# A change to a kernel

A Trainium2 kernel in Tile for eight cores. Each change is traced through the code before it is run; then its result is given, and at the end why.

## The inputs

The reference program's inputs, by name, type and shape, before any split over the cores:

~~~text
x: bfloat16 [2708, 512]
adj: bfloat16 [2708, 2708]
L1_gnn_Wks: bfloat16 [8, 512, 64]
L1_gnn_Wqs: bfloat16 [8, 512, 64]
L1_gnn_Wvs: bfloat16 [8, 512, 64]
L1_gnn_Wo: bfloat16 [8, 64, 512]
L2_gnn_W1: bfloat16 [512, 512]
L2_gnn_b1: bfloat16 [512]
L2_gnn_W3: bfloat16 [512, 512]
L2_gnn_b3: bfloat16 [512]
L2_gnn_Wf: bfloat16 [512, 512]
L2_gnn_bf: bfloat16 [512]
L3_gnn_W: bfloat16 [512, 512]
L3_gnn_b: bfloat16 [512]
~~~

## The kernel

This version passes the check below.

~~~python
from concourse import mybir
import concourse.bass as bass
from concourse.masks import make_identity
A = mybir.ActivationFunctionType
O = mybir.AluOpType
X = mybir.AxisListType
BF = mybir.dt.bfloat16
F32 = mybir.dt.float32
N = 2708
D = 512
P = 113
T3 = 3
R = 339
NC = 8
W2 = NC * R
G = NC * P
GRP = [list(range(8))]
ET = mybir.EngineType
SUM_MIN, SUM_MAX = 1e-30, 1e30
SYNC = mybir.DependencyInfo(mybir.DependencyClass.Sync, mybir.DependencyReason.DATA)
def input_shard_spec():
    return {}
def kernel(tc, ins, outs):
    with tc.sbuf_pool(name="sb", bufs=1) as sb, tc.psum_pool(name="ps", bufs=2) as pp:
        with tc.manual_schedule(engines={ET.PE, ET.Activation, ET.DVE, ET.Pool}):
            good, redo = body(tc, ins, outs, sb, pp)
        with tc.If(good < P):
            redo()
def body(tc, ins, outs, sb, pp):
    nc = tc.nc
    out = outs[0]
    x, adj = ins["x"], ins["adj"]
    pid_s = nc.sync.partition_id()
    start_s = nc.sync.snap((pid_s >> 1) * 677 + (pid_s % 2) * 338).with_bounds(min_val=0, max_val=N - R)
    pid_v = nc.vector.partition_id()
    xo = sb.tile([P, T3, D], BF, name="xo")
    adjn = sb.tile([P, T3, W2], BF, name="adjn", tag="big")
    nc.sync.dma_start(out=xo[:], in_=x[bass.ds(start_s, R), :].rearrange("(t p) f -> p t f", p=P))
    for t in range(T3):
        nc.gpsimd.memset(adjn[:, t, :].rearrange("p (k c) -> p k c", k=4)[:, :, R : R + 1], 0.0)
    for t in range(T3):
        rows = adj[bass.ds(start_s + t * P, P), :].rearrange("p (k c) -> p k c", k=4)
        dst = adjn[:, t, :].rearrange("p (k c) -> p k c", k=4)
        nc.sync.dma_start(out=dst[:, :, 0:R], in_=rows[:, :, 0:R])
        nc.sync.dma_start(out=dst[:, :, R + 1 : 2 * R], in_=rows[:, :, R : 2 * R - 1])
    ones = sb.tile([128, 512], BF, name="ones")
    nc.vector.memset(ones[:], 1.0)
    ident = sb.tile([128, 128], BF, name="ident")
    make_identity(nc, ident[:])
    mhalf = sb.tile([P, 8], F32, name="mhalf")
    nc.vector.memset(mhalf[:], -0.5)
    act0 = sb.tile([P, 8], F32, name="act0")
    nc.scalar.activation(act0[:], mhalf[:], A.Exp)
    def s_tile():
        return pp.tile([128, 2, 512], F32, name="s_ps", tag="s")
    def m_tile(k, shape=None, dt=F32):
        return pp.tile(shape or [128, 512], dt, name=f"m{k}_ps", tag=f"m{k}", bufs=1)
    def c_tile(shape=None, dt=F32):
        return pp.tile(shape or [128, 512], dt, name="c_ps", tag="c")
    warm = m_tile(0)
    def keep_warm(n, first=False):
        for i in range(n):
            nc.tensor.matmul(warm[:, 8:512], ones[:, 0:128], ones[:, 0:504], start=first and i == 0, stop=True, skip_group_check=True)
    keep_warm(14, True)
    h = sb.tile([P, T3, D], BF, name="h")
    mv = sb.tile([P, T3, 2], F32, name="mv")
    rstd = sb.tile([P, T3, 2], F32, name="rstd")
    def ln_stats(src, t):
        st = sb.tile([P, 6], F32, name="st", tag="st", bufs=3)
        nc.vector.bn_stats(st[:], src[:, t, :])
        nc.vector.bn_aggr(mv[:, t, :], st[:])
        nc.gpsimd.tensor_scalar(mv[:, t, 1:2], mv[:, t, 1:2], 1e-5, None, O.add)
        nc.gpsimd.tensor_tensor(rstd[:, t, 0:1], mv[:, t, 1:2], mhalf[:, 0:1], O.pow)
        nc.gpsimd.tensor_scalar(rstd[:, t, 1:2], mv[:, t, 0:1], rstd[:, t, 0:1], -1.0, O.mult, O.mult)
    def ln_act(src, t):
        return nc.scalar.activation(h[:, t, :], src[:, t, :], A.Relu, bias=rstd[:, t, 1:2], scale=rstd[:, t, 0:1])
    def send(cc, k, dst, src, repeat="R p f -> S p R f"):
        inc = cc.remote_dma_broadcast_einops(dst, src, remote_sem=cc.sems[k], repeat=repeat)
        cc.wait_inc(cc.sems[k], inc, acquire=[dst])
    g1 = sb.tile([P, NC, T3, D], BF, name="g1")
    g2 = sb.tile([P, NC, T3, 528], BF, name="g2")
    g2y = g2[:, :, :, 0:D]
    vall = g2[:].rearrange("p r t (j c) -> p r t j c", j=4)
    maskn = sb.tile([P, T3, W2], BF, name="maskn")
    incT = sb.tile([P, 24, T3, 114], BF, name="incT")
    adjT = sb.tile([P, 24, T3, 114], BF, name="adjT")
    cnt = sb.tile([P, T3], F32, name="cnt")
    sv = sb.tile([P, T3], F32, name="sv")
    rdeg0 = sb.tile([P, T3], F32, name="rdeg0")
    dsv = sb.tile([P, T3, P], BF, name="dsv")
    def count(t):
        nc.vector.tensor_scalar(maskn[:, t, :], adjn[:, t, :], 0.0, 0.0, O.is_gt, O.add, accum_out=cnt[:, t : t + 1])
        nc.gpsimd.tensor_scalar(sv[:, t : t + 1], cnt[:, t : t + 1], 1e-24, None, O.max)
        nc.gpsimd.tensor_tensor(sv[:, t : t + 1], sv[:, t : t + 1], mhalf[:, 0:1], O.pow)
        nc.vector.tensor_scalar(dsv[:, t, :], ident[:P, :P], sv[:, t : t + 1], None, O.mult)
    slots = {}
    def tr_evict(k, dstT, eng):
        q, g = k // 3, k % 3
        tl = slots[k]
        cp = nc.scalar.copy if eng == "A" else nc.vector.tensor_copy
        if k % 3 < 2:
            d = dstT[:, 8 * g : 8 * g + 8, q, 0:P].rearrange("p (a b) c -> p a b c", a=2)
            cp(d, tl[:P, :, 0 : 4 * P].rearrange("p a (b c) -> p a b c", b=4))
        else:
            for a in range(2):
                cp(dstT[:, 8 * g + 4 * a : 8 * g + 4 * a + 4, q, 0:P], tl[a][:P, 0 : 4 * P].rearrange("p (b c) -> p b c", b=4))
    def tr_mm(k, with_mask):
        q, g = k // 3, k % 3
        tl = slots[k]
        for i in range(8):
            c0 = (8 * g + i) * P
            bank = tl[:, i // 4, :] if k % 3 < 2 else tl[i // 4]
            o = bank[:P, (i % 4) * P : (i % 4 + 1) * P]
            if with_mask:
                nc.tensor.matmul(o, maskn[:, q, c0 : c0 + P], dsv[:, q, :], start=False, stop=True, skip_group_check=True)
            else:
                nc.tensor.matmul(o, adjn[:, q, c0 : c0 + P], ident[:P, :P], start=(i % 4 == 0), stop=True, skip_group_check=True)
    def tr_adj(k, eng):
        slots[k] = s_tile() if k % 3 < 2 else [c_tile(), c_tile()]
        tr_mm(k, False)
        tr_evict(k, adjT, eng)
    def tr_inc(k, eng):
        tr_mm(k, True)
        tr_evict(k, incT, eng)
    def degree(q):
        for m in range(24):
            nc.tensor.matmul(warm[:P, q : q + 1], incT[:, m, q, 0:P], ones[:P, 0:1], start=False, stop=(m == 23), skip_group_check=True)
        nc.vector.reciprocal(rdeg0[:, q : q + 1], warm[:P, q : q + 1])
    vx = sb.tile([P, T3, 4, 132], BF, name="vx")
    def startup(first_h):
        last = [first_h(0)]
        count(0)
        tr_adj(0, "A")
        tr_adj(1, "A")
        last.append(first_h(1))
        keep_warm(6)
        tr_inc(0, "D")
        tr_adj(2, "A")
        last.append(first_h(2))
        lasts.extend(last)
        count(1)
        nc.gpsimd.memset(vx[:], 1.0)
        tr_inc(1, "A")
        tr_adj(3, "A")
        tr_inc(2, "D")
        count(2)
        keep_warm(2)
        tr_adj(4, "A")
        tr_inc(3, "A")
        tr_adj(5, "D")
        degree(0)
    lasts = []
    with tc.collective(replica_groups=GRP, shared_outs=[g1[:]], sems=3) as cc:
        for t in range(T3):
            ln_stats(xo, t)
        def first_h(t):
            a = ln_act(xo, t)
            send(cc, t, g1[:, :, t, :], h[:, t, :])
            return a
        startup(first_h)
    def wdma(out_, in_, after):
        d = nc.sync.dma_start(out=out_, in_=in_)
        tc.add_manual_dep(d.ins, after.ins.name, SYNC, reason="loads behind the gathers")
    def load_wh(name, ap):
        w = sb.tile([128, 4, NC, 64], BF, name=name)
        for c in range(4):
            wdma(w[:, c], ap[:, c * 128 : (c + 1) * 128, :].rearrange("h p k -> p h k"), last_h)
        return w
    last_h = lasts[-1]
    wk = load_wh("wk", ins["L1_gnn_Wks"])
    wq = load_wh("wq", ins["L1_gnn_Wqs"])
    wv = load_wh("wv", ins["L1_gnn_Wvs"])
    def late_weights(after):
        bvec = sb.tile([128, 2, 4], BF, name="bvec")
        brow = sb.tile([1, 2, D], BF, name="brow")
        b13 = sb.tile([128, 2, 4], F32, name="b13")
        ws = []
        aps = (
            ("wo", ins["L1_gnn_Wo"].rearrange("h k f -> (h k) f")),
            ("w1", ins["L2_gnn_W1"]), ("w3", ins["L2_gnn_W3"]), ("wf", ins["L2_gnn_Wf"]), ("wl", ins["L3_gnn_W"]),
        )
        for i, (name, ap) in enumerate(aps):
            w = sb.tile([128, 4, D], BF, name=name)
            wdma(w[:], ap.rearrange("(c p) f -> p c f", p=128), after)
            ws.append(w)
            if i == 0:
                wdma(bvec[:, 0, :], ins["L2_gnn_b1"].rearrange("(c p) -> p c", p=128), after)
                wdma(bvec[:, 1, :], ins["L2_gnn_b3"].rearrange("(c p) -> p c", p=128), after)
                wdma(brow[:, 0, :], ins["L2_gnn_bf"].rearrange("(o f) -> o f", o=1), after)
                wdma(brow[:, 1, :], ins["L3_gnn_b"].rearrange("(o f) -> o f", o=1), after)
        return ws, bvec, brow, b13
    mrow = sb.tile([P, T3], F32, name="mrow")
    zrow = sb.tile([P, T3], F32, name="zrow")
    dm = sb.tile([P, T3, P], BF, name="dm")
    dz = sb.tile([P, T3, P], BF, name="dz")
    mb = sb.tile([128, R], BF, name="mb")
    zb = sb.tile([128, R], BF, name="zb")
    junk = g2[:].rearrange("p r t f -> p (r t f)")
    f0 = junk[:, 0 : W2 // 2]
    f1 = junk[:, W2 // 2 : W2 // 2 + 3 * (W2 // 4)].rearrange("p (t c) -> p t c", t=3)
    def tie_rows(part):
        hw = W2 // 4
        if part < 3:
            nc.vector.tensor_tensor(f0, adjn[:, part, 0 : W2 // 2], adjn[:, part, W2 // 2 :], O.max)
            nc.vector.tensor_tensor(f1[:, part, :], f0[:, 0:hw], f0[:, hw:], O.max)
        else:
            nc.vector.tensor_tensor(f1[:, :, 0:339], f1[:, :, 0:339], f1[:, :, 339:678], O.max)
            nc.vector.tensor_tensor(f1[:, :, 0:169], f1[:, :, 0:169], f1[:, :, 170:339], O.max)
            nc.vector.tensor_reduce(mrow[:], f1[:, :, 0:170], X.X, O.max)
            nc.vector.tensor_scalar(mrow[:], mrow[:], 1.0, None, O.max)
            nc.vector.tensor_scalar(zrow[:], mrow[:], 1.0, None, O.is_equal)
            for t in range(T3):
                nc.vector.tensor_scalar(dm[:, t, :], ident[:P, :P], mrow[:, t : t + 1], None, O.mult)
                nc.vector.tensor_scalar(dz[:, t, :], ident[:P, :P], zrow[:, t : t + 1], None, O.mult)
    def tie_bcast():
        pm = m_tile(0)
        for t in range(T3):
            nc.tensor.matmul(pm[:, t * P : (t + 1) * P], ones[:P, 0:128], dm[:, t, :], start=(t == 0), stop=True, skip_group_check=True)
        nc.vector.tensor_copy(mb[:], pm[:, :R])
        nc.vector.tensor_scalar(zb[:], mb[:], 1.0, None, O.is_equal)
    tT = maskn[:].rearrange("p t f -> p (t f)").rearrange("p (q t r c) -> p q t r c", q=3, t=3, r=8)
    adv = adjT[:].rearrange("p (r t) q c -> p r t q c", t=3)
    def tie_mask(q, t):
        nc.vector.tensor_tensor(
            tT[:, q, t], adv[:, :, t, q, 0:P], mb[:P, q * P : (q + 1) * P].unsqueeze(1).to_broadcast([P, 8, P]), O.is_equal
        )
        if t == q:
            flat = tT[:, q, q].rearrange("p r c -> p (r c)")
            blk = flat[:, bass.ds(nc.vector.snap(pid_v * P), P)]
            nc.vector.tensor_tensor(blk, blk, dz[:, q, :], O.max)
    x1 = sb.tile([P, T3, D], F32, name="x1")
    kT = sb.tile([128, T3, 4, P], BF, name="kT")
    qT = sb.tile([128, T3, 4, P], BF, name="qT")
    kall = sb.tile([128, T3, 4, G], BF, name="kall", tag="big")
    def rows_T(src, k):
        pt = m_tile(k, [128, 4, 256], BF)
        hT = sb.tile([128, 4, P], BF, name="hT", tag="hT", bufs=2)
        for c in range(4):
            nc.tensor.matmul(pt[:, c, 0:P], src[:, c * 128 : (c + 1) * 128], ident[:P, :P], is_transpose=True, start=True, stop=True)
        nc.vector.tensor_copy(hT[:], pt[:, :, 0:P])
        return hT
    def l0_part(ps, q, a, b):
        for i in range(a, b):
            t, r = i // 8, i % 8
            nc.tensor.matmul(ps[:P, :], incT[:, r * 3 + t, q, 0:P], g1[:, r, t, :], start=(i == 0), stop=(i == 23))
    x1_keep = nc.dram_tensor("x1_keep", [P, T3, D], F32).ap()
    def l0_fin(ps, q):
        nc.vector.scalar_tensor_tensor(x1[:, q, :], ps[:P, :], rdeg0[:, q : q + 1], xo[:, q, :], O.mult, O.add)
        nc.sync.dma_start(out=x1_keep[:, q, :], in_=x1[:, q, :])
        ln_stats(x1, q)
    def proj_T(w, hT, k, done):
        pk = m_tile(k)
        for j in range(4):
            for c in range(4):
                nc.tensor.matmul(
                    pk[:, j * P : (j + 1) * P], w[:, c, 2 * j : 2 * j + 2, :].rearrange("p h k -> p (h k)"), hT[:, c, :],
                    start=(c == 0 and j == 0), stop=(c == 3), skip_group_check=True,
                )
            if j == 1:
                yield
        done(pk[:, 0 : 4 * P].rearrange("p (j q) -> p j q", j=4))
        yield
    def project(cc, q, ks, with_z=True):
        hT = rows_T(h[:, q, :], ks[0])
        yield
        def k_done(pk):
            (nc.vector.tensor_copy if q else nc.scalar.copy)(kT[:, q], pk)
            send(cc, 2 * q, kall[:, q].rearrange("p j (r c) -> p j r c", r=8), kT[:, q], "R p j f -> S p j R f")
        yield from proj_T(wk, hT, ks[1], k_done)
        pv = m_tile(ks[2])
        for c in range(4):
            nc.tensor.matmul(pv[:P, :], hT[:, c, :], wv[:, c].rearrange("p h k -> p (h k)"), start=(c == 0), stop=(c == 3))
            if c == 1:
                yield
        nc.vector.tensor_copy(
            vx[:, q, :, 0:130].rearrange("p j (h k) -> p j h k", h=2)[:, :, :, 0:64],
            pv[:P, :].rearrange("p (j h k) -> p j h k", j=4, h=2),
        )
        send(cc, 2 * q + 1, g2[:, :, q, :], vx[:, q].rearrange("p j c -> p (j c)"))
        yield
        def q_done(pq):
            if not with_z:
                nc.vector.tensor_copy(qT[:, q], pq)
                return
            nc.vector.tensor_tensor(qT[:, q], pq, zb[:, q * P : (q + 1) * P].unsqueeze(1).to_broadcast([128, 4, P]), O.mult)
        yield from proj_T(wq, hT, ks[3], q_done)
    def run(g, n):
        for _ in range(n):
            next(g)
    NE = 5
    HW = 4 * P
    em = [sb.tile([P, 2 * HW + 16], BF, name=f"em{i}") for i in range(NE)]
    for i in range(NE):
        nc.gpsimd.memset(em[i][:, 2 * HW :], 0.0)
    units = [(q, t, j, hf) for q in range(T3) for t in range(T3) for j in range(4) for hf in range(2)]
    sps, accs = {}, {}
    def qk(u):
        if u >= len(units):
            return
        q, t, j, hf = units[u]
        sp = sps[u] = s_tile()
        for i in range(4):
            r = hf * 4 + i
            for hh in range(2):
                nc.tensor.matmul(
                    sp[:P, hh, i * P : (i + 1) * P],
                    kall[hh * 64 : hh * 64 + 64, t, j, r * P : (r + 1) * P], qT[hh * 64 : hh * 64 + 64, q, j, :],
                    start=(i == 0), stop=True, skip_group_check=True,
                )
    def soft(u):
        q, t, j, hf = units[u]
        e = sb.tile([P, 2, HW], BF, name="e", tag="e", bufs=3)
        m = em[u % NE]
        a = nc.scalar.activation(e[:], sps.pop(u)[:P, :, 0:HW], A.Exp, scale=0.125)
        mask = tT[:, q, t, hf * 4 : hf * 4 + 4, :].rearrange("p r c -> p (r c)").unsqueeze(1).to_broadcast([P, 2, HW])
        nc.vector.tensor_tensor(m[:, 0 : 2 * HW].rearrange("p (a b) -> p a b", a=2), e[:], mask, O.mult)
        return a
    def av(u):
        q, t, j, hf = units[u]
        if q not in accs:
            accs[q] = [c_tile(), c_tile()]
        for hh in range(2):
            a = accs[q][(2 * j + hh) // 4]
            col = ((2 * j + hh) % 4) * 65
            for i in range(4):
                nc.tensor.matmul(
                    a[:, col : col + 65], em[u % NE][:, hh * HW + i * P : hh * HW + i * P + 128], vall[:, hf * 4 + i, t, j, hh * 65 : hh * 65 + 65],
                    start=(t == 0 and col == 0 and hf == 0 and i == 0), stop=(t == 2 and hf == 1 and i == 3), skip_group_check=True,
                )
    rec = sb.tile([P, T3, NC], F32, name="rec")
    def attn_out(cc, q, on_act):
        oq = sb.tile([P, NC, 64], BF, name="oq", tag="oq", bufs=1)
        for i in range(2):
            v = accs[q][i][:P, 0:260].rearrange("p (h k) -> p h k", h=4)
            r = rec[:, q, 4 * i : 4 * i + 4]
            nc.vector.reciprocal(r, v[:, :, 64])
            nc.vector.tensor_tensor(oq[:, 4 * i : 4 * i + 4], v[:, :, 0:64], r.unsqueeze(2).to_broadcast([P, 4, 64]), O.mult)
        yield
        yield
        oT = rows_T(oq[:].rearrange("p h k -> p (h k)"), 0)
        yield
        yield
        po = m_tile(1)
        for j in range(4):
            nc.tensor.matmul(po[:P, :], oT[:, j, :], wo[:, j, :], start=(j == 0), stop=(j == 3))
            if j == 1:
                yield
        yield
        nc.vector.tensor_tensor(x1[:, q, :], po[:P, :], x1[:, q, :], O.add)
        yield
        yield
        ln_stats(x1, q)
        yield
        yield
        if on_act:
            ln_act(x1, q)
        else:
            hp = sb.tile([P, D], BF, name="hp", tag="hp", bufs=1)
            nc.vector.tensor_scalar(hp[:], x1[:, q, :], rstd[:, q, 0:1], rstd[:, q, 1:2], O.mult, O.add)
            yield
            nc.vector.tensor_scalar(h[:, q, :], hp[:], 0.0, None, O.max)
        if cc is not None:
            send(cc, q, g1[:, :, q, :], h[:, q, :])
    def step(u):
        a = soft(u)
        qk(u + 2)
        if u > 0:
            av(u - 1)
        return a
    acc0 = m_tile(1)
    tr_inc(4, "A")
    l0_part(acc0, 0, 0, 4)
    tie_rows(0)
    tr_adj(6, "A")
    l0_part(acc0, 0, 4, 8)
    tr_inc(5, "D")
    tr_adj(7, "A")
    l0_part(acc0, 0, 8, 12)
    degree(1)
    tie_rows(1)
    tr_inc(6, "A")
    tr_adj(8, "A")
    l0_part(acc0, 0, 12, 18)
    tr_inc(7, "D")
    l0_part(acc0, 0, 18, 24)
    tr_inc(8, "A")
    l0_fin(acc0, 0)
    tie_rows(2)
    tie_rows(3)
    acc1 = c_tile()
    l0_part(acc1, 1, 0, 8)
    degree(2)
    l0_part(acc1, 1, 8, 11)
    ln_act(x1, 0)
    with tc.collective(replica_groups=GRP, shared_outs=[kall[:], g2[:]], sems=6) as cc:
        pr0 = project(cc, 0, (1, 0, 1, 0))
        run(pr0, 1)
        l0_part(acc1, 1, 11, 14)
        run(pr0, 2)
        l0_part(acc1, 1, 14, 16)
        run(pr0, 2)
        l0_part(acc1, 1, 16, 18)
        tie_bcast()
        l0_part(acc1, 1, 18, 20)
        run(pr0, 2)
        l0_part(acc1, 1, 20, 24)
        l0_fin(acc1, 1)
        tie_mask(0, 0)
        acc2 = m_tile(1)
        l0_part(acc2, 2, 0, 16)
        tie_mask(0, 1)
        ln_act(x1, 1)
        pr1 = project(cc, 1, (0, 0, 0, 0))
        run(pr1, 1)
        l0_part(acc2, 2, 16, 18)
        run(pr1, 2)
        l0_part(acc2, 2, 18, 21)
        run(pr1, 2)
        l0_part(acc2, 2, 21, 24)
        tie_mask(0, 2)
        l0_fin(acc2, 2)
        qk(0)
        qk(1)
        pr2 = project(cc, 2, (0, 1, 0, 1))
        for u in range(12):
            a = step(u)
            if u == 4:
                ln_act(x1, 2)
            if u >= 5 and u < 10:
                run(pr2, 1)
            if u >= 10:
                run(pr1, 1)
    with tc.collective(replica_groups=GRP, shared_outs=[g1[:]], sems=3) as cc:
        hooks = []
        for u in range(12, len(units)):
            a = step(u)
            if u == 16:
                (wo, w1, w3, wf, wl), bvec, brow, b13 = late_weights(a)
            if u % 24 == 0:
                hooks.append(attn_out(cc, u // 24 - 1, False))
            for g in hooks:
                next(g, None)
            if u in (41, 43):
                run(pr2, 1)
            if u in (15, 17, 19, 37, 39, 45):
                k = (15, 17, 19, 37, 39, 45).index(u)
                tie_mask(1 + k // 3, k % 3)
            if u == 47:
                nc.vector.tensor_copy(b13[:], bvec[:])
        av(len(units) - 1)
        for _ in attn_out(cc, 2, True):
            pass
    ORDER = [(0, 0), (1, 0), (2, 0), (0, 1), (0, 2), (1, 1), (1, 2), (2, 1), (2, 2)]
    def agg(gsrc, aT, chain, pre=()):
        p2 = [s_tile(), s_tile()]
        tgt = [p2[0][:, 0, :], p2[0][:, 1, :], p2[1][:, 0, :], p2[1][:, 1, :]]
        live = list(pre)
        for q, t in ORDER:
            for half in range(2):
                for r in range(4 * half, 4 * half + 4):
                    for f in range(4):
                        nc.tensor.matmul(
                            tgt[f][:, q * P : (q + 1) * P], gsrc[:, r, t, f * 128 : (f + 1) * 128], aT[:, r * 3 + t, q, 0:P],
                            start=(q == 0 and t == 0 and r == 0), stop=(t == 2 and r == 7), skip_group_check=True,
                        )
                for g in live:
                    next(g, None)
            if t == 2:
                live.append(chain(q, [tg[:, q * P : (q + 1) * P] for tg in tgt], [b[:, :, q * P : (q + 1) * P] for b in p2]))
                next(live[-1])
        for _ in range(12):
            for g in live:
                next(g, None)
    def ev4(tgt, bias=None, pair=None):
        g = sb.tile([128, 4, P], BF, name="gT", tag="gT", bufs=2)
        if bias is None:
            nc.vector.tensor_copy(g[:, 0:2, :], pair[0])
            nc.scalar.copy(g[:, 2:4, :], pair[1])
            return g
        for f in range(4):
            if f % 2:
                nc.scalar.activation(g[:, f, :], tgt[f], A.Relu, bias=b13[:, bias, f : f + 1])
            else:
                nc.vector.tensor_scalar(g[:, f, :], tgt[f], b13[:, bias, f : f + 1], 0.0, O.add, O.max)
        return g
    def rows_mm(g, w, k, extra=()):
        py = m_tile(k)
        for c in range(4):
            nc.tensor.matmul(py[:P, :], g[:, c, :], w[:, c, :], start=(c == 0), stop=(c == 3 and not extra))
        for i, (l, r) in enumerate(extra):
            nc.tensor.matmul(py[:P, :], l, r, start=False, stop=(i == len(extra) - 1))
        return py[:P, :]
    ccol = sb.tile([P, 25], F32, name="ccol")
    call = sb.tile([P, NC, 25], F32, name="call")
    safe = sb.tile([P, 2, T3 * NC], F32, name="safe")
    safeb = sb.tile([P, 1], BF, name="safeb")
    nsafe = sb.tile([1, 1], mybir.dt.int32, name="nsafe")
    csum = sb.tile([P, 24], F32, name="csum")
    rdeg = sb.tile([P, T3], F32, name="rdeg")
    flg = sb.tile([P, 2], F32, name="flg")
    dup = sb.tile([P, 1], F32, name="dup")
    bb = sb.tile([P, D], BF, name="bb")
    cdr = sb.tile([P, T3], F32, name="cdr")
    nc.gpsimd.memset(flg[:, 0:1], 0.0)
    nc.gpsimd.memset(flg[:, 1:2], -1.0)
    def mask_step(i):
        for m in range(3 * i, 3 * i + 3):
            nc.vector.tensor_scalar(incT[:, m, :, 0:P], adjT[:, m, :, 0:P], 0.0, 0.0, O.not_equal, O.add, accum_out=ccol[:, m : m + 1])
    rsum = maskn[:, 0:2, :].rearrange("p t f -> p (t f)")[:, 0 : 12 * R]
    def degrees():
        for i in range(8):
            mask_step(i)
            yield
        nc.vector.tensor_copy(dup[:], flg[:, bass.ds(nc.vector.snap(pid_v % 2), 1)])
        nc.vector.scalar_tensor_tensor(ccol[:, 0:24], incT[:, :, 0, 0], dup[:], ccol[:, 0:24], O.mult, O.add)
        flat = rec[:].rearrange("p q h -> p (q h)")
        nc.vector.tensor_scalar(safe[:, 0, :], flat, SUM_MIN, None, O.is_ge)
        nc.vector.tensor_scalar(safe[:, 1, :], flat, SUM_MAX, None, O.is_le)
        nc.vector.tensor_reduce(ccol[:, 24:25], safe[:].rearrange("p a b -> p (a b)"), X.X, O.min)
        t1 = rsum[:].rearrange("p (m c) -> p m c", m=12)
        for i in range(4):
            nc.vector.tensor_tensor(t1[:, 3 * i : 3 * i + 3].rearrange("p m (q c) -> p m q c", q=3), incT[:, 3 * i : 3 * i + 3, :, 0:P], incT[:, 12 + 3 * i : 15 + 3 * i, :, 0:P], O.add)
            if i % 2:
                yield
        nc.vector.tensor_tensor(t1[:, 0:6], t1[:, 0:6], t1[:, 6:12], O.add)
        yield
        nc.vector.tensor_tensor(t1[:, 0:3], t1[:, 0:3], t1[:, 3:6], O.add)
        nc.vector.tensor_tensor(t1[:, 0], t1[:, 0], t1[:, 1], O.add)
        nc.vector.tensor_tensor(t1[:, 0], t1[:, 0], t1[:, 2], O.add)
        yield
    def phase1(pre=()):
        with tc.collective(replica_groups=GRP, shared_outs=[g2[:]], sems=3) as cc:
            def conv1(q, tgt, pair):
                g = ev4(tgt, pair=pair)
                yield
                ph = c_tile()
                for f in range(4):
                    for c in range(4):
                        nc.tensor.matmul(ph[:, f * P : (f + 1) * P], w1[:, c, f * 128 : (f + 1) * 128], g[:, c, :], start=(c == 0 and f == 0), stop=(c == 3), skip_group_check=True)
                hr = ev4([ph[:, f * P : (f + 1) * P] for f in range(4)], 0)
                yield
                py = rows_mm(hr, w3, q % 2)
                nc.scalar.copy(h[:, q, :], py)
                send(cc, q, g2[:, :, q, 0:D], h[:, q, :])
            agg(g1, adjT, conv1, pre)
    phase1([degrees()])
    def phase2(first):
        outs_ = [g1[:], call[:]] if first else [g1[:]]
        with tc.collective(replica_groups=GRP, shared_outs=outs_, sems=4 if first else 3) as cc:
            def conv2(q, tgt, pair):
                g = ev4(tgt, 1)
                yield
                py = rows_mm(g, wf, q % 2, [(ones[0:1, :P], brow[:, 0, :])])
                th = sb.tile([P, D], F32, name="th", tag="th", bufs=1)
                nc.scalar.activation(th[:], py, A.Tanh)
                nc.vector.tensor_tensor(x1[:, q, :], x1[:, q, :], th[:], O.add)
                ln_stats(x1, q)
                yield
                yield
                yield
                ln_act(x1, q)
                send(cc, q, g1[:, :, q, :], h[:, q, :])
            if first:
                send(cc, 3, call[:], ccol[:])
            agg(g2y, adjT, conv2)
    phase2(True)
    ov = out[:, :].rearrange("(k c) f -> c k f", k=4)
    def scales():
        own = sb.tile([P, T3], F32, name="own")
        pr = c_tile()
        nc.tensor.matmul(pr[:P, :], ones[0:1, :P], brow[:, 1, :], start=True, stop=True)
        nc.vector.tensor_copy(bb[:], pr[:P, :])
        yield
        pr = c_tile()
        for q in range(T3):
            nc.tensor.matmul(pr[:P, q : q + 1], rsum[:, q * P : (q + 1) * P], ones[:P, 0:1], start=(q == 0), stop=True, skip_group_check=True)
        yield
        nc.vector.tensor_reduce(csum[:], call[:, :, 0:24].rearrange("p r m -> p m r"), X.X, O.add)
        yield
        nc.vector.memset(own[:], 0.0)
        nc.vector.tensor_scalar(own[0:1, 0:1], dup[0:1, :], -1.0, None, O.mult)
        nc.vector.tensor_tensor(rdeg[:], csum[:, bass.ds(nc.vector.snap(pid_v * 3), 3)], own[:], O.add)
        nc.vector.reciprocal(rdeg[:], rdeg[:])
        yield
        nc.vector.tensor_tensor(cdr[:], pr[:P, 0:T3], rdeg[:], O.mult)
        nc.vector.tensor_reduce(safeb[:], call[:, :, 24], X.X, O.min)
        yield
        pn = m_tile(0)
        nc.tensor.matmul(pn[0:1, 0:1], safeb[:], ones[:P, 0:1], start=True, stop=True)
        yield
        nc.vector.tensor_copy(nsafe[:], pn[0:1, 0:1])
        for q in range(T3):
            yield
            nc.vector.scalar_tensor_tensor(x1[:, q, :], bb[:], cdr[:, q : q + 1], x1[:, q, :], O.mult, O.add)
    def add_bias():
        for q in range(T3):
            nc.vector.scalar_tensor_tensor(x1[:, q, :], bb[:], cdr[:, q : q + 1], x1[:, q, :], O.mult, O.add)
            yield
    def phase3(pre):
        with tc.collective(replica_groups=GRP, shared_outs=[g2[:]], sems=3) as cc:
            def final(q, tgt, pair):
                g = ev4(tgt, pair=pair)
                yield
                py = rows_mm(g, wl, q % 2)
                nc.vector.scalar_tensor_tensor(h[:, q, :], py, rdeg[:, q : q + 1], x1[:, q, :], O.mult, O.add)
                send(cc, q, g2[:, :, q, 0:D], h[:, q, :])
                nc.sync.dma_start(out=ov[q * P : (q + 1) * P], in_=g2[:, 0:8:2, q, 0:D])
                lo = 1 if q == 0 else 0
                (nc.scalar if q == 2 else nc.sync).dma_start(out=ov[338 + q * P + lo : 338 + (q + 1) * P], in_=g2[lo:, 1:8:2, q, 0:D])
            agg(g1, incT, final, [pre])
    phase3(scales())
    good = nc.values_load(nsafe[0:1, 0:1], min_val=0, max_val=P)
    def redo():
        nc.sync.dma_start(out=x1[:], in_=x1_keep[:])
        with tc.collective(replica_groups=GRP, shared_outs=[kall[:], g2[:]], sems=6) as cc:
            for q in range(T3):
                ln_stats(x1, q)
                ln_act(x1, q)
                for _ in project(cc, q, (0, 1, 0, 1), with_z=False):
                    pass
        adq, ex = maskn[:, 0, :], maskn[:, 1, :]
        exT = maskn[:, 2, :].rearrange("p (m c) -> p m c", m=24)
        scr = g1[:].rearrange("p r t f -> p (r t f)").bitcast(F32)
        bias, sc = scr[:, 0:W2], scr[:, W2 : 2 * W2]
        mx = sb.tile([P, 2], F32, name="mx")
        for q in range(T3):
            rows = adj[bass.ds(start_s + q * P, P), :].rearrange("p (k c) -> p k c", k=4)
            dst = adq.rearrange("p (k c) -> p k c", k=4)
            nc.gpsimd.memset(dst[:, :, R : R + 1], 0.0)
            nc.sync.dma_start(out=dst[:, :, 0:R], in_=rows[:, :, 0:R])
            nc.sync.dma_start(out=dst[:, :, R + 1 : 2 * R], in_=rows[:, :, R : 2 * R - 1])
            blk = adq[:, bass.ds(nc.vector.snap(pid_v * R + q * P), P)]
            nc.vector.tensor_tensor(blk, blk, ident[:P, :P], O.max)
            nc.vector.tensor_scalar(bias, adq, -1.0, 1e16, O.add, O.mult)
            accs[q] = [c_tile(), c_tile()]
            for hd in range(NC):
                j, hh = hd // 2, hd % 2
                for t in range(T3):
                    sp = s_tile()
                    for a in range(2):
                        nc.tensor.matmul(
                            sp[:P, a, 0:HW], qT[hh * 64 : hh * 64 + 64, q, j, :], kall[hh * 64 : hh * 64 + 64, t, j, a * HW : (a + 1) * HW],
                            start=True, stop=True,
                        )
                    for a in range(2):
                        v4 = [z.rearrange("p (r t c) -> p r t c", r=8, t=3)[:, 4 * a : 4 * a + 4, t, :] for z in (sc, bias)]
                        nc.vector.scalar_tensor_tensor(v4[0], sp[:P, a, 0:HW].rearrange("p (r c) -> p r c", r=4), 0.125, v4[1], O.mult, O.add)
                nc.vector.tensor_reduce(mx[:, 0:1], sc, X.X, O.max)
                nc.vector.tensor_scalar(mx[:, 1:2], mx[:, 0:1], -1.0, None, O.mult)
                nc.scalar.activation(ex, sc, A.Exp, bias=mx[:, 1:2])
                for g in range(3):
                    pt = m_tile(g % 2, [128, 8, 128], BF)
                    for i in range(8):
                        m = 8 * g + i
                        nc.tensor.matmul(pt[:P, i, 0:P], ex[:, m * P : (m + 1) * P], ident[:P, :P], is_transpose=True, start=True, stop=True)
                    nc.vector.tensor_copy(exT[:, 8 * g : 8 * g + 8, :], pt[:P, :, 0:P])
                col = (hd % 4) * 65
                for m in range(24):
                    nc.tensor.matmul(
                        accs[q][hd // 4][:P, col : col + 65], exT[:, m, :], vall[:, m // 3, m % 3, j, hh * 65 : hh * 65 + 65],
                        start=(hd % 4 == 0 and m == 0), stop=(m == 23), skip_group_check=True,
                    )
            for _ in attn_out(None, q, True):
                pass
        with tc.collective(replica_groups=GRP, shared_outs=[g1[:]], sems=3) as cc:
            for q in range(T3):
                send(cc, q, g1[:, :, q, :], h[:, q, :])
        phase1()
        phase2(False)
        phase3(add_bias())
    return good, redo
~~~

## The check

Each version is built for the chip and then run in the instruction-level simulator with its race detector on. The run must end, and the outputs must be finite and agree with the reference within bounds. A version can fail by a data race, a semaphore race, a deadlock, NaN or inf, wrong values, a read of memory that it has not written, or a refusal by the build. The simulator fills memory that was never written with NaN and refuses most reads of bytes that still belong to an earlier tile. Tile gives a tile its slot at its first write; tiles of one tag take their slots in the order in which the code first writes them, while other ready work may be reordered; a deadlock over slots is found when the kernel is built.

## Change 1, to the kernel above

~~~diff
--- before.py
+++ after.py
@@ -93,6 +93,8 @@
         nc.gpsimd.tensor_scalar(sv[:, t : t + 1], cnt[:, t : t + 1], 1e-24, None, O.max)
         nc.gpsimd.tensor_tensor(sv[:, t : t + 1], sv[:, t : t + 1], mhalf[:, 0:1], O.pow)
         nc.vector.tensor_scalar(dsv[:, t, :], ident[:P, :P], sv[:, t : t + 1], None, O.mult)
+    junk = g2[:].rearrange("p r t f -> p (r t f)")
+    jact = junk[:, 6000 : 6000 + W2]
     slots = {}
     def tr_evict(k, dstT, eng):
         q, g = k // 3, k % 3
@@ -122,6 +124,13 @@
     def tr_inc(k, eng):
         tr_mm(k, True)
         tr_evict(k, incT, eng)
+    rs = sb.tile([P, T3], F32, name="rs")
+    svb = sb.tile([P, T3], BF, name="svb")
+    def row_sum(t):
+        nc.gpsimd.tensor_scalar(svb[:, t : t + 1], sv[:, t : t + 1], 1.0, None, O.mult)
+        nc.gpsimd.tensor_scalar(sv[:, t : t + 1], svb[:, t : t + 1], 1.0, None, O.mult)
+        nc.scalar.activation(jact, adjn[:, t, :], A.Copy, accum_out=rs[:, t : t + 1])
+        nc.gpsimd.tensor_scalar(rdeg0[:, t : t + 1], cnt[:, t : t + 1], sv[:, t : t + 1], rs[:, t : t + 1], O.mult, O.add)
     def degree(q):
         for m in range(24):
             nc.tensor.matmul(warm[:P, q : q + 1], incT[:, m, q, 0:P], ones[:P, 0:1], start=False, stop=(m == 23), skip_group_check=True)
@@ -195,7 +204,6 @@
     dz = sb.tile([P, T3, P], BF, name="dz")
     mb = sb.tile([128, R], BF, name="mb")
     zb = sb.tile([128, R], BF, name="zb")
-    junk = g2[:].rearrange("p r t f -> p (r t f)")
     f0 = junk[:, 0 : W2 // 2]
     f1 = junk[:, W2 // 2 : W2 // 2 + 3 * (W2 // 4)].rearrange("p (t c) -> p t c", t=3)
     def tie_rows(part):
@@ -335,23 +343,27 @@
             r = rec[:, q, 4 * i : 4 * i + 4]
             nc.vector.reciprocal(r, v[:, :, 64])
             nc.vector.tensor_tensor(oq[:, 4 * i : 4 * i + 4], v[:, :, 0:64], r.unsqueeze(2).to_broadcast([P, 4, 64]), O.mult)
-        yield
-        yield
+        spread = 0 if on_act else 1
+        yield
+        for _ in range(spread):
+            yield
         oT = rows_T(oq[:].rearrange("p h k -> p (h k)"), 0)
         yield
-        yield
+        for _ in range(spread):
+            yield
         po = m_tile(1)
         for j in range(4):
             nc.tensor.matmul(po[:P, :], oT[:, j, :], wo[:, j, :], start=(j == 0), stop=(j == 3))
-            if j == 1:
-                yield
-        yield
+            if j == 1 and spread:
+                yield
+        for _ in range(spread):
+            yield
         nc.vector.tensor_tensor(x1[:, q, :], po[:P, :], x1[:, q, :], O.add)
-        yield
-        yield
+        for _ in range(2 * spread):
+            yield
         ln_stats(x1, q)
-        yield
-        yield
+        for _ in range(2 * spread):
+            yield
         if on_act:
             ln_act(x1, q)
         else:
@@ -367,6 +379,39 @@
         if u > 0:
             av(u - 1)
         return a
+    ORDER = [(0, 0), (1, 0), (2, 0), (0, 1), (0, 2), (1, 1), (1, 2), (2, 1), (2, 2)]
+    HEAD = 4
+    class Agg:
+        def __init__(self, gsrc, aT, live):
+            self.gsrc, self.aT, self.live = gsrc, aT, live
+            self.p2 = [s_tile(), s_tile()]
+            self.tgt = [self.p2[0][:, 0, :], self.p2[0][:, 1, :], self.p2[1][:, 0, :], self.p2[1][:, 1, :]]
+            self.blocks(ORDER[:HEAD], None)
+        def rest(self, chain, pre=()):
+            self.live = list(pre)
+            self.blocks(ORDER[HEAD:], chain)
+            return self.live
+        def blocks(self, order, chain):
+            for q, t in order:
+                for half in range(2):
+                    for r in range(4 * half, 4 * half + 4):
+                        for f in range(4):
+                            nc.tensor.matmul(
+                                self.tgt[f][:, q * P : (q + 1) * P], self.gsrc[:, r, t, f * 128 : (f + 1) * 128], self.aT[:, r * 3 + t, q, 0:P],
+                                start=(q == 0 and t == 0 and r == 0), stop=(t == 2 and r == 7), skip_group_check=True,
+                            )
+                    for g in self.live:
+                        next(g, None)
+                if t == 2:
+                    cut_ = slice(q * P, (q + 1) * P)
+                    self.live.append(chain(q, [tg[:, cut_] for tg in self.tgt], [b[:, :, cut_] for b in self.p2]))
+                    next(self.live[-1])
+            if chain is None:
+                drain(self.live)
+    def drain(live):
+        for _ in range(12):
+            for g in live:
+                next(g, None)
     acc0 = m_tile(1)
     tr_inc(4, "A")
     l0_part(acc0, 0, 0, 4)
@@ -376,7 +421,6 @@
     tr_inc(5, "D")
     tr_adj(7, "A")
     l0_part(acc0, 0, 8, 12)
-    degree(1)
     tie_rows(1)
     tr_inc(6, "A")
     tr_adj(8, "A")
@@ -384,14 +428,16 @@
     tr_inc(7, "D")
     l0_part(acc0, 0, 18, 24)
     tr_inc(8, "A")
+    row_sum(1)
     l0_fin(acc0, 0)
     tie_rows(2)
     tie_rows(3)
     acc1 = c_tile()
     l0_part(acc1, 1, 0, 8)
-    degree(2)
     l0_part(acc1, 1, 8, 11)
     ln_act(x1, 0)
+    row_sum(2)
+    nc.vector.reciprocal(rdeg0[:, 1:3], rdeg0[:, 1:3])
     with tc.collective(replica_groups=GRP, shared_outs=[kall[:], g2[:]], sems=6) as cc:
         pr0 = project(cc, 0, (1, 0, 1, 0))
         run(pr0, 1)
@@ -448,29 +494,9 @@
             if u == 47:
                 nc.vector.tensor_copy(b13[:], bvec[:])
         av(len(units) - 1)
-        for _ in attn_out(cc, 2, True):
-            pass
-    ORDER = [(0, 0), (1, 0), (2, 0), (0, 1), (0, 2), (1, 1), (1, 2), (2, 1), (2, 2)]
-    def agg(gsrc, aT, chain, pre=()):
-        p2 = [s_tile(), s_tile()]
-        tgt = [p2[0][:, 0, :], p2[0][:, 1, :], p2[1][:, 0, :], p2[1][:, 1, :]]
-        live = list(pre)
-        for q, t in ORDER:
-            for half in range(2):
-                for r in range(4 * half, 4 * half + 4):
-                    for f in range(4):
-                        nc.tensor.matmul(
-                            tgt[f][:, q * P : (q + 1) * P], gsrc[:, r, t, f * 128 : (f + 1) * 128], aT[:, r * 3 + t, q, 0:P],
-                            start=(q == 0 and t == 0 and r == 0), stop=(t == 2 and r == 7), skip_group_check=True,
-                        )
-                for g in live:
-                    next(g, None)
-            if t == 2:
-                live.append(chain(q, [tg[:, q * P : (q + 1) * P] for tg in tgt], [b[:, :, q * P : (q + 1) * P] for b in p2]))
-                next(live[-1])
-        for _ in range(12):
-            for g in live:
-                next(g, None)
+        last = attn_out(cc, 2, True)
+        next(last)
+        ag = Agg(g1, adjT, [last])
     def ev4(tgt, bias=None, pair=None):
         g = sb.tile([128, 4, P], BF, name="gT", tag="gT", bufs=2)
         if bias is None:
@@ -485,11 +511,12 @@
         return g
     def rows_mm(g, w, k, extra=()):
         py = m_tile(k)
+        n = w.shape[2]
         for c in range(4):
-            nc.tensor.matmul(py[:P, :], g[:, c, :], w[:, c, :], start=(c == 0), stop=(c == 3 and not extra))
+            nc.tensor.matmul(py[:P, 0:n], g[:, c, :], w[:, c, :], start=(c == 0), stop=(c == 3 and not extra))
         for i, (l, r) in enumerate(extra):
-            nc.tensor.matmul(py[:P, :], l, r, start=False, stop=(i == len(extra) - 1))
-        return py[:P, :]
+            nc.tensor.matmul(py[:P, 0:n], l, r, start=False, stop=(i == len(extra) - 1))
+        return py[:P, 0:n]
     ccol = sb.tile([P, 25], F32, name="ccol")
     call = sb.tile([P, NC, 25], F32, name="call")
     safe = sb.tile([P, 2, T3 * NC], F32, name="safe")
@@ -528,7 +555,7 @@
         nc.vector.tensor_tensor(t1[:, 0], t1[:, 0], t1[:, 1], O.add)
         nc.vector.tensor_tensor(t1[:, 0], t1[:, 0], t1[:, 2], O.add)
         yield
-    def phase1(pre=()):
+    def phase1(ag, pre=()):
         with tc.collective(replica_groups=GRP, shared_outs=[g2[:]], sems=3) as cc:
             def conv1(q, tgt, pair):
                 g = ev4(tgt, pair=pair)
@@ -542,9 +569,33 @@
                 py = rows_mm(hr, w3, q % 2)
                 nc.scalar.copy(h[:, q, :], py)
                 send(cc, q, g2[:, :, q, 0:D], h[:, q, :])
-            agg(g1, adjT, conv1, pre)
-    phase1([degrees()])
-    def phase2(first):
+            return Agg(g2y, adjT, ag.rest(conv1, pre))
+    def scales():
+        own = sb.tile([P, T3], F32, name="own")
+        pr = c_tile()
+        nc.tensor.matmul(pr[:P, :], ones[0:1, :P], brow[:, 1, :], start=True, stop=True)
+        nc.vector.tensor_copy(bb[:], pr[:P, :])
+        yield
+        pr = c_tile()
+        for q in range(T3):
+            nc.tensor.matmul(pr[:P, q : q + 1], rsum[:, q * P : (q + 1) * P], ones[:P, 0:1], start=(q == 0), stop=True, skip_group_check=True)
+        yield
+        nc.vector.tensor_reduce(csum[:], call[:, :, 0:24].rearrange("p r m -> p m r"), X.X, O.add)
+        yield
+        nc.vector.memset(own[:], 0.0)
+        nc.vector.tensor_scalar(own[0:1, 0:1], dup[0:1, :], -1.0, None, O.mult)
+        nc.vector.tensor_tensor(rdeg[:], csum[:, bass.ds(nc.vector.snap(pid_v * 3), 3)], own[:], O.add)
+        nc.vector.reciprocal(rdeg[:], rdeg[:])
+        yield
+        nc.vector.tensor_tensor(cdr[:], pr[:P, 0:T3], rdeg[:], O.mult)
+        nc.vector.tensor_reduce(safeb[:], call[:, :, 24], X.X, O.min)
+        yield
+        pn = m_tile(0)
+        nc.tensor.matmul(pn[0:1, 0:1], safeb[:], ones[:P, 0:1], start=True, stop=True)
+        yield
+        nc.vector.tensor_copy(nsafe[:], pn[0:1, 0:1])
+    ag = phase1(ag, [degrees()])
+    def phase2(ag, first):
         outs_ = [g1[:], call[:]] if first else [g1[:]]
         with tc.collective(replica_groups=GRP, shared_outs=outs_, sems=4 if first else 3) as cc:
             def conv2(q, tgt, pair):
@@ -558,57 +609,33 @@
                 yield
                 yield
                 yield
+                yield
                 ln_act(x1, q)
                 send(cc, q, g1[:, :, q, :], h[:, q, :])
             if first:
                 send(cc, 3, call[:], ccol[:])
-            agg(g2y, adjT, conv2)
-    phase2(True)
+            return Agg(g1, incT, ag.rest(conv2) + ([scales()] if first else []))
+    ag = phase2(ag, True)
     ov = out[:, :].rearrange("(k c) f -> c k f", k=4)
-    def scales():
-        own = sb.tile([P, T3], F32, name="own")
-        pr = c_tile()
-        nc.tensor.matmul(pr[:P, :], ones[0:1, :P], brow[:, 1, :], start=True, stop=True)
-        nc.vector.tensor_copy(bb[:], pr[:P, :])
-        yield
-        pr = c_tile()
-        for q in range(T3):
-            nc.tensor.matmul(pr[:P, q : q + 1], rsum[:, q * P : (q + 1) * P], ones[:P, 0:1], start=(q == 0), stop=True, skip_group_check=True)
-        yield
-        nc.vector.tensor_reduce(csum[:], call[:, :, 0:24].rearrange("p r m -> p m r"), X.X, O.add)
-        yield
-        nc.vector.memset(own[:], 0.0)
-        nc.vector.tensor_scalar(own[0:1, 0:1], dup[0:1, :], -1.0, None, O.mult)
-        nc.vector.tensor_tensor(rdeg[:], csum[:, bass.ds(nc.vector.snap(pid_v * 3), 3)], own[:], O.add)
-        nc.vector.reciprocal(rdeg[:], rdeg[:])
-        yield
-        nc.vector.tensor_tensor(cdr[:], pr[:P, 0:T3], rdeg[:], O.mult)
-        nc.vector.tensor_reduce(safeb[:], call[:, :, 24], X.X, O.min)
-        yield
-        pn = m_tile(0)
-        nc.tensor.matmul(pn[0:1, 0:1], safeb[:], ones[:P, 0:1], start=True, stop=True)
-        yield
-        nc.vector.tensor_copy(nsafe[:], pn[0:1, 0:1])
-        for q in range(T3):
-            yield
-            nc.vector.scalar_tensor_tensor(x1[:, q, :], bb[:], cdr[:, q : q + 1], x1[:, q, :], O.mult, O.add)
     def add_bias():
         for q in range(T3):
             nc.vector.scalar_tensor_tensor(x1[:, q, :], bb[:], cdr[:, q : q + 1], x1[:, q, :], O.mult, O.add)
             yield
-    def phase3(pre):
-        with tc.collective(replica_groups=GRP, shared_outs=[g2[:]], sems=3) as cc:
+    def phase3(ag, pre):
+        with tc.collective(replica_groups=GRP, shared_outs=[g2[:]], sems=4) as cc:
             def final(q, tgt, pair):
                 g = ev4(tgt, pair=pair)
                 yield
-                py = rows_mm(g, wl, q % 2)
-                nc.vector.scalar_tensor_tensor(h[:, q, :], py, rdeg[:, q : q + 1], x1[:, q, :], O.mult, O.add)
-                send(cc, q, g2[:, :, q, 0:D], h[:, q, :])
-                nc.sync.dma_start(out=ov[q * P : (q + 1) * P], in_=g2[:, 0:8:2, q, 0:D])
-                lo = 1 if q == 0 else 0
-                (nc.scalar if q == 2 else nc.sync).dma_start(out=ov[338 + q * P + lo : 338 + (q + 1) * P], in_=g2[lo:, 1:8:2, q, 0:D])
-            agg(g1, incT, final, [pre])
-    phase3(scales())
+                for hf in range(2 if q == 2 else 1):
+                    cols = slice(hf * 256, hf * 256 + 256) if q == 2 else slice(0, D)
+                    py = rows_mm(g, wl[:, :, cols], (q + hf) % 2)
+                    nc.vector.scalar_tensor_tensor(h[:, q, cols], py, rdeg[:, q : q + 1], x1[:, q, cols], O.mult, O.add)
+                    send(cc, q + hf, g2[:, :, q, cols], h[:, q, cols])
+                    nc.sync.dma_start(out=ov[q * P : (q + 1) * P, :, cols], in_=g2[:, 0:8:2, q, cols])
+                    lo = 1 if q == 0 else 0
+                    (nc.scalar if q == 2 else nc.sync).dma_start(out=ov[338 + q * P + lo : 338 + (q + 1) * P, :, cols], in_=g2[lo:, 1:8:2, q, cols])
+            drain(ag.rest(final, [pre]))
+    phase3(ag, add_bias())
     good = nc.values_load(nsafe[0:1, 0:1], min_val=0, max_val=P)
     def redo():
         nc.sync.dma_start(out=x1[:], in_=x1_keep[:])
@@ -665,7 +692,7 @@
         with tc.collective(replica_groups=GRP, shared_outs=[g1[:]], sems=3) as cc:
             for q in range(T3):
                 send(cc, q, g1[:, :, q, :], h[:, q, :])
-        phase1()
-        phase2(False)
-        phase3(add_bias())
+        ag = phase1(Agg(g1, adjT, []))
+        ag = phase2(ag, False)
+        phase3(ag, add_bias())
     return good, redo
~~~

### Trace

1. Hunks in order.
- `junk` moves up; new `jact = junk[:, 6000 : 6000 + W2]` inside g2.
- New `rs`, `svb`, `row_sum(t)`; it rewrites `sv` and writes `rdeg0`, on Pool and ACT.
- `attn_out`: `spread` is 0 or 1 and sets the yields.
- `ORDER`, `HEAD = 4`, class `Agg` and `drain` replace `agg`; tag "s".
- `degree(1)` and `degree(2)` go; `row_sum(1)`, `row_sum(2)` and one reciprocal over `rdeg0[:, 1:3]` come.
- The last `attn_out` becomes the live list of an `Agg` over g1, inside the g1 collective.
- `rows_mm` takes width `n = w.shape[2]`.
- `phase1` and `phase2` return a new `Agg`; `scales` moves into phase2 and loses its x1 loop; conv2 gains a yield.
- `phase3`: four semaphores, two column halves for q=2, `add_bias` as pre.
- `redo` passes `Agg` objects along.

2. `jact` extent. A g2 row holds 8*3*528 = 12672 elements. `jact` covers 6000 to 8712. `f1` ends at 1356 + 3*678 = 3390. DVE's tie work and ACT's dump are disjoint and both in range. Both calls of `row_sum` precede the collective that lists `g2[:]` in `shared_outs`, as `tie_rows(3)` does, so a peer's write into g2 falls behind that entry.

3. Does `row_sum(t)` give the same degree? incT holds adj + mask*sv with dsv rounded to bf16. The sum over the 24 blocks is therefore sum(adj) + cnt*bf16(sv). `svb` rounds, `sv` takes the rounded value back, and the last line forms cnt*sv + rs. adjn's column R is set to zero by memset. Only the bf16 rounding of the incT entries differs, a small relative term. `sv` is rewritten after dsv read it, a tracked access. The two pointer scalars are both F32, and Pool touches SBUF only. `accum_out` is F32, and ScalarE has an accumulator output.

4. Is rdeg0 ready in time? Column 0 still comes from `degree(0)` in startup. `l0_fin(acc0, 0)` reads column 0 only. `l0_fin(acc1, 1)` comes after `nc.vector.reciprocal(rdeg0[:, 1:3], rdeg0[:, 1:3])`, and both columns were written by then. `cnt` for t = 1, 2 was filled in startup.

5. adjn shares tag "big" with kall. `row_sum(2)` reads adjn on ACT before the collective that first writes kall, so the release has its reader ahead of it in the code. `warm` loses its late users, so m0 is simply freed earlier.

6. Generator counts. For `on_act=False` the yields are 2, 2, j==1, 1, 2, 2, as before. For True: oq, yield, rows_T, yield, then the rest through `send`. `next(last)` runs the oq part, so the accs[2] reads and rec for q=2 are emitted. In `blocks`, (0,0) half 0 runs rows_T, and half 1 runs po, ln and `send(cc, 2, ...)`. The send stays inside the `with`.

7. What does the head read? ORDER[:4] is (0,0), (1,0), (2,0), (0,1): g1 at t = 0 and 1. Sends 0 and 1 came from hooks begun at u=24 and u=48; 24 calls remain from u=48, more than the about dozen yields, so both acquires precede the head. The t=2 read, (0,2), is first in `rest`, after send 2. Across cores, PE waits only on sends whose inputs were queued earlier on every core, so no cycle forms.

8. PSUM. Tag s is 2 slots of 2 banks, m0 and m1 one bank each, c two: 8 in all. Each tgt[f] is its own bank; `start` is true only for q==0, t==0, r==0, so one first_mm clears each bank. The Trainium skill's PSUM page says later groups on disjoint columns then find clear bits and overwrite. Between head and rest the other matmuls go to the m and c banks, so the open sums survive.

9. Can the next `Agg` wait on slots for ever? `ag.rest(...)` is evaluated before the constructor, and `next(self.live[-1])` runs `ev4` straight after append, in conv1, conv2 and final alike. All reads of the old p2 are thus emitted before the new s tiles are first written.

10. phase1 by hand. conv1 q=0 is appended after (0,2); (1,1) half 0 does ph, half 1 sends. q=1 sends in (2,1). q=2 finishes in the new head's (0,0). That head reads g2y at t = 0, 0, 0, 1, all sent before. `degrees` has 12 yields and needs 13 calls: 10 in rest, the rest in the head, finished before phase2 sends `ccol`.

11. phase2 with the extra yield. The send is call 6. q=0: (2,1) half 0. q=1: calls 2 to 5 in (2,1) and (2,2), call 6 in the head's (0,0) half 0. q=2: (2,0) half 0. The head reads t=1 at (0,1), after send 1. So the fourth yield does not push an acquire past its reader. incT was rewritten as the mask by `degrees` earlier.

12. `scales` in the head: 6 yields, 7 calls, out of 8 plus 12 drain calls. It uses c tiles, which conv2 does not, and m0 at call 6, after conv2 q=2 took m0 in call 2. `call` is gathered by send 3 at phase2's start. `rsum`, `dup` and `rdeg` are written before they are read; `nsafe` is before `values_load`.

13. `add_bias` in phase3: q=0 and q=1 in (0,2), q=2 in (1,1) half 0. `final` for q=0 reads x1 in its second call, (1,1) half 0, after pre in list order. All conv2 `ln_stats` reads of x1 came before. In redo cdr, bb and rdeg still hold.

14. `final`, q=2: cols 0:256 and 256:512, m0 then m1, semaphores 2 and 3 of 4; q = 0, 1 use 0 and 1, so none is shared. `py[:P, 0:256]`, `h[:, q, cols]` and x1 agree; `ov[..., cols]` is [113, 4, 256] on both sides of the DMA. The halves are disjoint, and each DMA follows its own acquire.

15. g1 is next a shared out in phase2, whose entry follows every phase1 rest read; g2 in phase3 follows phase2's g2y reads. How the entry gates peers is not printed, but the order of accesses against entries is kept. SBUF grows by two tiles of a few bytes.

16. No fault was found. The riskiest access is the head's read of g1 at t=1 in phase2, closed by send 1 at call 6 in (0,0) half 0. What remains is the collective's unseen entry and exit. The forecast is a pass.

Verdict before the run: it passes the check (chance of passing: 83 in 100).

### Result

The version passed the check.

## Why change 1 passed

A near version read memory that it had not written, or went out of bounds:

~~~text
concourse.bass_interp.WorkerFailure: Worker process crashed during simulation: 1 (exit code 1), 2 (exit code 1), 3 (exit code 1), 4 (exit code 1), 5 (exit code 1), 7 (exit code 1), 8 (exit code 1)
Worker 1 raised RuntimeError: Attempt to read data for sbuf tensor rdeg_2445 (id: 152) accessed memory that's uninitialized
(The other workers' errors are in this exception's `raised`, and on stderr.)
~~~

From that version to this one:

~~~diff
--- before.py
+++ after.py
@@ -571,4 +571,28 @@
                 send(cc, q, g2[:, :, q, 0:D], h[:, q, :])
             return Agg(g2y, adjT, ag.rest(conv1, pre))
+    def scales():
+        own = sb.tile([P, T3], F32, name="own")
+        pr = c_tile()
+        nc.tensor.matmul(pr[:P, :], ones[0:1, :P], brow[:, 1, :], start=True, stop=True)
+        nc.vector.tensor_copy(bb[:], pr[:P, :])
+        yield
+        pr = c_tile()
+        for q in range(T3):
+            nc.tensor.matmul(pr[:P, q : q + 1], rsum[:, q * P : (q + 1) * P], ones[:P, 0:1], start=(q == 0), stop=True, skip_group_check=True)
+        yield
+        nc.vector.tensor_reduce(csum[:], call[:, :, 0:24].rearrange("p r m -> p m r"), X.X, O.add)
+        yield
+        nc.vector.memset(own[:], 0.0)
+        nc.vector.tensor_scalar(own[0:1, 0:1], dup[0:1, :], -1.0, None, O.mult)
+        nc.vector.tensor_tensor(rdeg[:], csum[:, bass.ds(nc.vector.snap(pid_v * 3), 3)], own[:], O.add)
+        nc.vector.reciprocal(rdeg[:], rdeg[:])
+        yield
+        nc.vector.tensor_tensor(cdr[:], pr[:P, 0:T3], rdeg[:], O.mult)
+        nc.vector.tensor_reduce(safeb[:], call[:, :, 24], X.X, O.min)
+        yield
+        pn = m_tile(0)
+        nc.tensor.matmul(pn[0:1, 0:1], safeb[:], ones[:P, 0:1], start=True, stop=True)
+        yield
+        nc.vector.tensor_copy(nsafe[:], pn[0:1, 0:1])
     ag = phase1(ag, [degrees()])
     def phase2(ag, first):
@@ -591,34 +615,7 @@
             if first:
                 send(cc, 3, call[:], ccol[:])
-            return Agg(g1, incT, ag.rest(conv2))
+            return Agg(g1, incT, ag.rest(conv2) + ([scales()] if first else []))
     ag = phase2(ag, True)
     ov = out[:, :].rearrange("(k c) f -> c k f", k=4)
-    def scales():
-        own = sb.tile([P, T3], F32, name="own")
-        pr = c_tile()
-        nc.tensor.matmul(pr[:P, :], ones[0:1, :P], brow[:, 1, :], start=True, stop=True)
-        nc.vector.tensor_copy(bb[:], pr[:P, :])
-        yield
-        pr = c_tile()
-        for q in range(T3):
-            nc.tensor.matmul(pr[:P, q : q + 1], rsum[:, q * P : (q + 1) * P], ones[:P, 0:1], start=(q == 0), stop=True, skip_group_check=True)
-        yield
-        nc.vector.tensor_reduce(csum[:], call[:, :, 0:24].rearrange("p r m -> p m r"), X.X, O.add)
-        yield
-        nc.vector.memset(own[:], 0.0)
-        nc.vector.tensor_scalar(own[0:1, 0:1], dup[0:1, :], -1.0, None, O.mult)
-        nc.vector.tensor_tensor(rdeg[:], csum[:, bass.ds(nc.vector.snap(pid_v * 3), 3)], own[:], O.add)
-        nc.vector.reciprocal(rdeg[:], rdeg[:])
-        yield
-        nc.vector.tensor_tensor(cdr[:], pr[:P, 0:T3], rdeg[:], O.mult)
-        nc.vector.tensor_reduce(safeb[:], call[:, :, 24], X.X, O.min)
-        yield
-        pn = m_tile(0)
-        nc.tensor.matmul(pn[0:1, 0:1], safeb[:], ones[:P, 0:1], start=True, stop=True)
-        yield
-        nc.vector.tensor_copy(nsafe[:], pn[0:1, 0:1])
-        for q in range(T3):
-            yield
-            nc.vector.scalar_tensor_tensor(x1[:, q, :], bb[:], cdr[:, q : q + 1], x1[:, q, :], O.mult, O.add)
     def add_bias():
         for q in range(T3):
@@ -639,5 +636,5 @@
                     (nc.scalar if q == 2 else nc.sync).dma_start(out=ov[338 + q * P + lo : 338 + (q + 1) * P, :, cols], in_=g2[lo:, 1:8:2, q, cols])
             drain(ag.rest(final, [pre]))
-    phase3(ag, scales())
+    phase3(ag, add_bias())
     good = nc.values_load(nsafe[0:1, 0:1], min_val=0, max_val=P)
     def redo():
~~~

The place that broke in the near version was `rdeg`, which `scales` writes in its fourth call and `final` reads in its second. `Agg` now runs `ORDER[:HEAD]`, four blocks, a phase early, so a generator passed as `pre` to `rest` gets only the blocks after it.

In the near version `phase3(ag, scales())` gave `scales` two calls in (0,2). `final` for q=0 then ran `ev4`. In (1,1) half 0 came `scales` call 3 (`csum`) and then `final` call 2, which reads `rdeg[:, q : q + 1]`. The write, `nc.vector.tensor_tensor(rdeg[:], ...)`, falls in call 4, in half 1. That fits the message: `rdeg_2445` is uninitialized.

Here `ag.rest(conv2) + ([scales()] if first else [])` puts `scales` in the head run inside phase2: call 4 comes in (1,0) half 1, and call 7, in (0,1) half 0, finishes it before `final` exists. Only `add_bias` remains as `pre`; its q=0 add precedes `final`'s read of `x1`. In the original kernel `agg` gave `pre` ten calls over five blocks before `final` was appended. The deciding rule, that reading unwritten memory fails, comes from the check and the message; the order comes from the code.

On a chip. No chip run of this version is shown, and a pass in the simulator leaves that open.

The trace in hindsight. The forecast was right. Step 12 decided it: `scales` has 6 yields and 7 calls, run within the phase2 head's 8 calls, so `rdeg` is written before phase3. Step 13 places `final`'s second call in (1,1) half 0, the very call at which the near version read `rdeg`. Step 16 called the g1 read at t=1 the riskiest access; the near run shows that `rdeg` is the access that broke when `scales` ran a phase later, and step 12 had closed it. The yield list of step 6 for `on_act=False` leaves out the one after `hp`, which the change does not touch, so there are 11 yields and 12 calls, within the 24 of step 7. Steps 2 and 15 rested on the collective's entry, whose code is not printed; the pass leaves no fault there in the simulator.

To carry over. When a loop that steps helper generators is split and its first blocks move into an earlier phase, recount each helper's calls in the remaining blocks against the first consumer of what it writes.
